# A change to a kernel

A Trainium2 kernel in raw Bass. Each change is traced through the code before it is run; then its result is given, and at the end why.

## The inputs

From the reference program:

~~~python
kernel_name = 'mk_decoder_preln_d2_seqx_r8_5e5c4a'
~~~

The reference program's inputs, by name, type and shape:

~~~text
x: float32 [4, 256, 256]
ctx_512: float32 [4, 256, 64]
L0_attn_q_w: float32 [2048, 256]
L0_attn_q_b: float32 [2048]
L0_attn_k_w: float32 [2048, 256]
L0_attn_k_b: float32 [2048]
L0_attn_v_w: float32 [2048, 256]
L0_attn_v_b: float32 [2048]
L0_attn_a_w: float32 [16, 256]
L0_attn_a_b: float32 [16]
L0_attn_b_w: float32 [16, 256]
L0_attn_b_b: float32 [16]
L0_attn_og_w: float32 [2048, 256]
L0_attn_o_w: float32 [256, 2048]
L0_attn_o_b: float32 [256]
L0_xattn_W_k: float32 [64, 64]
L0_xattn_b_k: float32 [64]
L0_xattn_ln_gamma: float32 [256]
L0_xattn_ln_beta: float32 [256]
L0_ffn_U: float32 [8, 256, 64]
L0_ffn_V: float32 [8, 64, 256]
L0_ffn_W1: float32 [256, 256]
L0_ffn_b1: float32 [256]
L0_ffn_W2: float32 [256, 8]
L0_ffn_b2: float32 [8]
L1_attn_Wqkv_w: float32 [768, 256]
L1_attn_Wqkv_b: float32 [768]
L1_attn_out_w: float32 [256, 256]
L1_attn_out_b: float32 [256]
L1_xattn_Wq: float32 [2048, 256]
L1_xattn_w_kc_q: float32 [16, 128, 192]
L1_xattn_w_kc_kv: float32 [16, 128, 64]
L1_xattn_W_qr: float32 [16, 192, 64]
L1_xattn_W_kr: float32 [16, 64, 64]
L1_xattn_Wo: float32 [256, 2048]
L1_ffn_w_gate: float32 [256, 8]
L1_ffn_w_gate_up: float32 [8, 256, 256]
L1_ffn_w_down: float32 [8, 128, 256]
L1_ffn_w_sh_gate_up: float32 [256, 1024]
L1_ffn_w_sh_down: float32 [512, 256]
~~~

## The kernel

This version passes the check below. Parts that the changes do not touch are left out, as marked.

~~~python
from contextlib import ExitStack, contextmanager
import concourse.bass as bass
from concourse import mybir
F32 = mybir.dt.float32
F32R = mybir.dt.float32r
ALU = mybir.AluOpType
ACT = mybir.ActivationFunctionType
AX_X = mybir.AxisListType.X
ds = bass.ds
P = 128
B, S, D = 4, 256, 256
T = B * S
NT = T // P
KT = D // P
TB = S // P
# ... lines 16 to 37 left out
def ln_before(s, b):
    return 2 * B + WOVEN.index((s, b)) if s in (2, 3) else B * s + b
# ... lines 40 to 123 left out
def decoder(nc, a, out):
    ctx = ExitStack()
    with ctx:
# ... lines 127 to 130 left out
        bank = [ctx.enter_context(nc.psum_tensor(f"bank{n}", [P, 512], F32)) for n in range(8)]
        X = sb("X", [P, NT, D])
        HN = sb("HN", [P, NT, D])
        HT = sb("HT", [P, KT, T])
# ... lines 135 to 137 left out
        ln_mv = sb("ln_mv", [P, NT, 2])
        ln_var = sb("ln_var", [P, NT])
        ln_r = sb("ln_r", [P, NT])
        ln_t = sb("ln_t", [P, NT])
        ln_rstd = sb("ln_rstd", [P, NT])
        ln_none = sb("ln_none", [P, 1])
        half = sb("half", [P, 2 * NT])
        big = sb("big", [P, 16384])
        work = sb("work", [P, 9216])
        o_w = sb("o_w", [P, H0, D])
        b_w = sb("b_w", [P, KT, H0])
        bb_row = sb("bb_row", [P, H0])
        ob_row = sb("ob_row", [P, D])
        mask = sb("mask", [P, P])
        beta = sb("beta", [P, NT, H0])
        bt = work[:, 7 * T:7 * T + 6 * NT * H0].rearrange("p (n c) -> p n c", n=6)
        norm = sb("norm", [P, 4, 2 * NT])
        sumsq = sb("sumsq", [P, 2, 2, NT])
        outT = big[:, :].rearrange("p (h t) -> p h t", h=H0)
        qkT = work[:, 0:2 * T].rearrange("p (n t) -> p n t", n=2)
        qk_tok = work[:, 2 * T:3 * T].rearrange("p (t c) -> p t c", t=4)
        attn = work[:, 3 * T:4 * T].rearrange("p (t i) -> p t i", t=NT)
        v_tok = work[:, 4 * T:6 * T].rearrange("p (j t d) -> p j t d", j=2, t=NT)
        gate = work[:, 6 * T:8 * T].rearrange("p (j t d) -> p j t d", j=2, t=NT)
        tanh_g = work[:, 8 * T:8 * T + 256].rearrange("p (n d) -> p n d", n=2)
        qkv_b = work[:, 8 * T + 256:9 * T].rearrange("p (j c) -> p j c", j=2)
        gated = HN[:, 0:NT // 2, :].rearrange("p (t o) d -> p t o d", t=NT // 2).rearrange("p t o (u d) -> p (t o u) d", u=2)
        w_new = HN[:, NT // 2:NT, :].rearrange("p t d -> p (t d)")
        w_first = o_w[:, 0:KT * 4 * D0 // D, :].rearrange("p h d -> p (h d)")
        sq_out = sb("sq_out", [P, 2, D0])
        PJ = bank[0:3]
        TQ = bank[3][:, :].rearrange("p (n t) -> p n t", n=2)
        SC = [b[:, :].rearrange("p (t i) -> p t i", t=4) for b in bank[4:6]]
        OV = [b[:, :].rearrange("p (t d) -> p t d", t=4) for b in bank[6:8]]
        PRB = bank[6][:, 0:NT * H0]
        ctx_tok = work[:, 3 * T:3 * T + NT * XC].rearrange("p (t c) -> p t c", t=NT)
        ctxT = work[0:XC, 2 * T:3 * T]
        wk_T = sb("wk_T", [XC, XC])
        bk_col = sb("bk_col", [XC, 1])
        bk_row = sb("bk_row", [P, XC])
        kvT = sb("kvT", [XC, T])
        kv = sb("kv", [P, NT, XC])
        cos_k = work[:, 0:2 * XC].rearrange("p (t c) -> p t c", t=TB)
        sin_k = work[:, 2 * XC:4 * XC].rearrange("p (t c) -> p t c", t=TB)
        rot_k = work[:, 4 * XC:4 * XC + NT * XC].rearrange("p (t c) -> p t c", t=NT)
        lat2 = work[:, 5 * T:6 * T].rearrange("p (t c) -> p t c", t=NT)
        lat = sb("lat", [P, NT, XC])
        latT = sb("latT", [P, T])
        x_sim = work[:, 0:1024].rearrange("p (n t j) -> p n t j", n=2, t=TB)
        x_e = work[:, 1024:2048].rearrange("p (n t j) -> p n t j", n=2, t=TB)
        x_oT = work[0:XC, 2048:2560].rearrange("p (n i) -> p n i", n=2)
        x_stat = sb("x_stat", [P, TB, 6])
        x_mv = sb("x_mv", [P, TB, 2])
        x_v = sb("x_v", [P, 4, TB])
        x_nm = sb("x_nm", [P, 2, TB])
        x_sum = sb("x_sum", [P, 2, TB])
        x_rc = sb("x_rc", [P, TB])
        XO = bank[4]
        XS = bank[5][:, :].rearrange("p (t j) -> p t j", t=TB)
        f_b1 = sb("f_b1", [P, KT])
        f_w2 = sb("f_w2", [P, KT, FK])
        f_b2 = sb("f_b2", [P, FK])
        f_h = work[:, 2560:3072].rearrange("p (m t) -> p m t", m=KT)
        f_vx = work[:, 3072:4096].rearrange("p (m t) -> p m t", m=FM)
        f_ax = work[:, 4096:5120].rearrange("p (m t) -> p m t", m=FM)
        f_aT = work[0:FK, 5120:5376]
        f_al = sb("f_al", [P, 4, TB, FK])
        f_st = sb("f_st", [P, 3, TB])
        FH = bank[0][:, :].rearrange("p (m t) -> p m t", m=KT)
        FL = bank[1][:, 0:TB * FK].rearrange("p (t k) -> p t k", t=TB)
# ... lines 208 to 214 stand in the diff
        kc_kv = big[:, 8192:8192 + H2 * XC].rearrange("p (h c) -> p h c", h=H2)
        qr_T = big[0:R2, 9216:9216 + H2 * Q2].rearrange("p (h q) -> p h q", h=H2)
        kr_T = big[0:R2, 12288:12288 + H2 * XC].rearrange("p (h c) -> p h c", h=H2)
        a_b = sb("a_b", [P, 6])
        a_bs = sb("a_bs", [P, 6])
        a_par = sb("a_par", [P, 2])
        aob_row = sb("aob_row", [P, D])
        a_q = work[:, 0:512].rearrange("p (m t) -> p m t", m=KT)
        a_k = work[:, 512:1536].rearrange("p (o m t) -> p o m t", o=2, m=KT)
        a_qn = big[:, 8192:8704].rearrange("p (m t) -> p m t", m=KT)
        a_kn = big[:, 8704:9728].rearrange("p (o m t) -> p o m t", o=2, m=KT)
        a_vT = work[:, 1536:2048].rearrange("p (m t) -> p m t", m=KT)
        a_v = work[:, 2048:2048 + TB * H1 * P].rearrange("p (l h c) -> p l h c", l=TB, h=H1)
        a_vd = [work[:, 2048 + n * HM * P:2048 + n * HM * P + HM * (P + D1)].rearrange("p (h c) -> p h c", h=HM)[:, :, 0:D1]
                for n in range(TB * KT)]
        a_p = work[:, 6272:7808].rearrange("p (n t s) -> p n t s", n=3, t=TB)
        a_cT = HN[:, TB:2 * TB, :]
        a_pT = HN[:, 2 * TB:4 * TB, :].rearrange("p (n l) t -> p n l t", n=2)
        a_nm = sb("a_nm", [P, 3, TB])
        a_sum = sb("a_sum", [P, 3, TB])
        a_rc = sb("a_rc", [P, 3, TB])
        AS = [b[:, :].rearrange("p (t s) -> p t s", t=TB) for b in (bank[2], bank[3], bank[0])]
        AT = [b[:, :].rearrange("p (l t) -> p l t", l=TB) for b in bank[4:6]]
        AC = bank[6:8]
        AB = bank[1][:, :].rearrange("p (m t) -> p m t", m=KT)
        l_q = work[:, 0:1024]
        l_rot = work[0:QH, 1024:3072].rearrange("p (o t) -> p o t", o=2)
        l_pr = work[0:QH, 3072:5120].rearrange("p (n t) -> p n t", n=4)
        l_p = work[:, 6144:7168].rearrange("p (n t l) -> p n t l", n=2, t=TB)
        l_pT = work[:, 7680:8192].rearrange("p (l t) -> p l t", l=TB)
        l_cT = big[:, 8192:16384].rearrange("p (m t) -> p m t", m=H2 // 2)
        g_now = work[0:QH, 8192:8192 + 8 * XC].rearrange("p (o j n c) -> p o j n c", o=2, j=2, n=2)
        l_nm = sb("l_nm", [P, 2, TB])
        l_sum = sb("l_sum", [P, 2, TB])
        l_rc = sb("l_rc", [P, 2, TB])
        LR = bank[2:4]
        LU = bank[4]
        LS = bank[5][:, :].rearrange("p (t l) -> p t l", t=TB)
        LT = bank[6][:, :].rearrange("p (l t) -> p l t", l=TB)
        LC = bank[7][:, :].rearrange("p (n t) -> p n t", n=2)
        e_gate = sb("e_gate", [P, KT, E6])
        e_rev = sb("e_rev", [P, E6])
        e_gu = big[:, 0:4096].rearrange("p (k e f) -> p k e f", k=KT, e=E6)
        e_sgu = big[:, 4096:6144].rearrange("p (k f) -> p k f", k=KT)
        e_dn = big[:, 6144:8192].rearrange("p (e d) -> p e d", e=E6)
        e_r = work[:, 4096:4096 + 6 * NT * E6].rearrange("p (n t e) -> p n t e", n=6, t=NT)
        e_s = sb("e_s", [P, 6, NT])
        e_comb = sb("e_comb", [P, NT, E6])
        e_th = work[:, 2048:2560].rearrange("p (n t) -> p n t", n=2)
        e_sg = work[:, 2560:3072].rearrange("p (n t) -> p n t", n=2)
        e_act = work[:, 3072:3584].rearrange("p (n t) -> p n t", n=2)
        EG = [b[:, :].rearrange("p (g t) -> p g t", g=2) for b in bank[0:2]]
        EY = [b[:, :].rearrange("p (t d) -> p t d", t=TB) for b in bank[2:4]]
        ES = bank[4:6]
        EL = bank[6][:, 0:NT * E6].rearrange("p (t e) -> p t e", t=NT)
        def passing(stack, name, shape, dt=F32):
            return stack.enter_context(nc.sbuf_tensor(name, shape, dt))
        with ExitStack() as early:
            H_hi, H_lo = passing(early, "H_hi", [P, KT, T], F32R), passing(early, "H_lo", [P, KT, T], F32R)
            W_hi, W_lo = [passing(early, n, [P, 2, KT, 4 * D0], F32R) for n in ("W_hi", "W_lo")]
        w5 = sb("w5", [P, 2, KT * K2 + Q2])
        e_sdn = sb("e_sdn", [P, SF, D])
        cos_q = sb("cos_q", [QH, 2, S])
        sin_q = sb("sin_q", [QH, 2, S])
        Gw = sb("Gw", [QH, 2, H2, XC])
        with ExitStack() as mid:
            f_wvu = passing(mid, "f_wvu", [P, 2048])
            gam_row = passing(mid, "gam_row", [P, S])
            bet_row = passing(mid, "bet_row", [P, S])
            f_w1 = passing(mid, "f_w1", [P, KT, D])
# ... lines 285 to 316 left out
        ln_tr = sem("ln_tr")
        ln_ht = sem("ln_ht")
# ... lines 319 to 357 left out
        xo_ok = sem("xo_ok")
# ... lines 359 to 365 left out
        fh_ok = sem("fh_ok")
# ... lines 367 to 377 left out
        fo_read = sem("fo_read")
# ... lines 379 to 491 left out
        def _(pool):
# ... lines 493 to 495 left out
            def ln_power(s, b, place=None):
                at = TB * b if place is None else place
                pool.wait_ge(ln_ve, ln_before(s, b) + 1)
# ... lines 499 to 540 left out
            pool.wait_ge(fo_read, B)
# ... lines 542 to 602 left out
        def _(v):
# ... lines 604 to 616 left out
            def ln_apply(s, b, place=None):
                at = TB * b if place is None else place
                two = slice(at, at + TB)
                v.wait_ge(ln_pw, ln_before(s, b) + 1)
# ... lines 621 to 735 left out
                mask_scores(H0 - 1, n)
            for n in range(2):
                gate_out(H0 - 1, 1, n, True)
            def similarity(b):
                n = b % 2
                v.wait_ge(xs_mm, b + 1)
                if b >= 2:
                    v.wait_ge(xs_exp, b - 1)
                for t in range(TB):
                    ins = nc.vector.bn_stats(x_stat[:, t, :], XS[:, t, :])
                link(ins)
                for t in range(TB):
                    ins = nc.vector.bn_aggr(x_mv[:, t, :], x_stat[:, t, :])
                link(ins)
                nc.vector.tensor_scalar(x_v[:, 0, :], x_mv[:, :, 1], X0_EPS, None, ALU.add).then_inc(xs_ve, 1)
                for t in range(TB):
                    ins = nc.vector.scalar_tensor_tensor(out=x_sim[:, n, t, :], in0=XS[:, t, :],
                                                         scalar=x_mv[:, t, 0:1], in1=gam_row[:, :],
                                                         op0=ALU.subtract, op1=ALU.mult)
                ins.then_inc(xs_free, 1)
                v.wait_ge(xs_pw, b + 1)
                link(nc.vector.scalar_tensor_tensor(out=x_v[:, 2, :], in0=x_v[:, 1, :], scalar=-0.5, in1=x_v[:, 1, :],
                                                    op0=ALU.mult, op1=ALU.mult))
                link(nc.vector.tensor_tensor(x_v[:, 2, :], x_v[:, 2, :], x_v[:, 0, :], ALU.mult))
                link(nc.vector.scalar_tensor_tensor(out=x_v[:, 3, :], in0=x_v[:, 2, :], scalar=1.5, in1=x_v[:, 1, :],
                                                    op0=ALU.add, op1=ALU.mult))
                for t in range(TB):
                    ins = nc.vector.scalar_tensor_tensor(out=x_sim[:, n, t, :], in0=x_sim[:, n, t, :],
                                                         scalar=x_v[:, 3, t:t + 1], in1=bet_row[:, :],
                                                         op0=ALU.mult, op1=ALU.add)
                link(ins)
                nc.vector.tensor_reduce(x_nm[:, n, :], x_sim[:, n], AX_X, ALU.max, negate=True).then_inc(xs_nm, 1)
            def attend_context(b):
                n = b % 2
                v.wait_ge(xs_exp, b + 1)
                link(nc.vector.reciprocal(x_rc[:, :], x_sum[:, n, :]))
                for t in range(TB):
                    ins = nc.vector.scalar_tensor_tensor(out=X[:, TB * b + t, :], in0=x_e[:, n, t, :],
                                                         scalar=x_rc[:, t:t + 1], in1=X[:, TB * b + t, :],
                                                         op0=ALU.mult, op1=ALU.add)
                link(ins)
            def mixture(b):
                wide = [P, TB, FK]
                lg, ex, al = f_al[:, 0], f_al[:, 1], f_al[:, 2]
                v.wait_ge(fl_mm, b + 1)
                link(nc.vector.tensor_tensor(lg, FL, f_b2[:, :].unsqueeze(1).broadcast_to(wide), ALU.add))
                link(nc.vector.tensor_reduce(f_st[:, 0, :], lg, AX_X, ALU.max))
                nc.vector.tensor_tensor(lg, lg, f_st[:, 0, :].unsqueeze(2).broadcast_to(wide), ALU.subtract).then_inc(fl_ex, 1)
                v.wait_ge(fl_e, b + 1)
                link(nc.vector.tensor_reduce(f_st[:, 1, :], ex, AX_X, ALU.add))
                link(nc.vector.reciprocal(f_st[:, 2, :], f_st[:, 1, :]))
                nc.vector.tensor_tensor(al, ex, f_st[:, 2, :].unsqueeze(2).broadcast_to(wide), ALU.mult).then_inc(fl_al, 1)
            def weigh(b):
                for n in range(2):
                    v.wait_ge(fa_mm, 2 * b + n + 1)
                    v.wait_ge(fx_ok, 2 * b + n + 1)
                    nc.vector.tensor_tensor(f_ax[:, 2 * n:2 * n + 2, :], f_vx[:, 2 * n:2 * n + 2, :], FA[n],
                                            ALU.mult).then_inc(fa_ok, 1)
                v.wait_ge(fo_mm, b + 1)
                nc.vector.tensor_tensor(X[:, TB * b:TB * b + TB, :], X[:, TB * b:TB * b + TB, :], FO, ALU.add).then_inc(fo_read, 1)
                v.wait_ge(fo_read, b + 1)
            v.wait_ge(x_bias, 1)
            v.wait_ge(ld_2, 32)
            for t in range(NT):
                v.wait_ge(o_mm, t + 1)
                nc.vector.tensor_tensor(X[:, t, :], X[:, t, :], bank[t % 2][:, 0:D], ALU.add).then_inc(o_read, 1)
                if t % TB == TB - 1:
                    v.wait_ge(o_read, t + 1)
                    ln_rows(1, t // TB)
                    if t // TB >= 2:
# ... lines 806 to 818 stand in the diff
                v.wait_ge(av_tr, b + 1)
                if after:
                    v.wait_ge(ac_mm, KT * b)
                for n in range(TB * KT):
                    ins = nc.vector.tensor_copy(a_vd[n], bank[1][:, n * P:n * P + P].rearrange("p (h c) -> p h c", h=HM))
                ins.then_inc(av_ok, 1)
            def next_keys(b):
                v.wait_ge(a_ok, 3 * b + 2)
                nc.vector.tensor_copy(a_k, a_kn).then_inc(a_now, 1)
            def heads(b, between, more):
                for n in range(H1 + 2):
                    if n < H1:
                        v.wait_ge(as_mm, H1 * b + n + 1)
                        nc.vector.tensor_reduce(a_nm[:, n % 3, :], AS[n % 3], AX_X, ALU.max, negate=True).then_inc(as_nm, 1)
                    if n == 0:
                        value_rows(b, between)
                    if 1 <= n <= H1:
                        v.wait_ge(as_exp, H1 * b + n)
                        nc.vector.reciprocal(a_rc[:, (n - 1) % 3, :], a_sum[:, (n - 1) % 3, :]).then_inc(as_rc, 1)
                    if n == H1 - 1 and more:
                        next_keys(b + 1)
                    if n >= 2 and n % 2:
                        v.wait_ge(at_mm, H1 * b + n - 1)
                        nc.vector.tensor_copy(a_pT[:, 1], AT[1]).then_inc(at_od, 1)
                    if n == LN_AT and between:
                        attend_self(b - 1)
                    if n == LN_AT + 1 and between:
                        ln_stats(4, b - 1, 0)
                    if n == LN_AT + 2 and between:
                        ln_apply(4, b - 1, 0)
            def attend_self(b):
                v.wait_ge(ao_mm, b + 1)
                xb = X[:, ds(TB * b, TB), :]
                link(nc.vector.tensor_tensor(xb, xb, AB, ALU.add))
                v.sem_inc(ao_read, 1)
            v.wait_ge(ld_4, 16 * 7)
            nc.vector.tensor_scalar(a_bs[:, 0:2], a_b[:, 0:2], D1 ** -0.5, None, ALU.mult)
            nc.vector.tensor_scalar(a_bs[:, 2:4], a_b[:, 2:4], a_par[:, 0:1], None, ALU.mult)
            nc.vector.tensor_scalar(a_bs[:, 4:6], a_b[:, 2:4], a_par[:, 1:2], None, ALU.mult).then_inc(consts, 1)
            v.wait_ge(x_bias, 2)
            next_keys(0)
            heads(0, False, True)
            with nc.vector.Fori(1, B - 1) as b, link.over(b, 1, B - 1, 6):
                heads(b, True, True)
            heads(B - 1, True, False)
            attend_self(B - 1)
            ln_rows(4, B - 1, 0)
            def rotate(r, part, after):
                if part == 0:
                    v.wait_ge(lb_mm, r + 1)
                    if after:
                        v.wait_ge(lb_add, r)
                products = ((0, cos_q[:, 0]), (1, sin_q[:, 0]), (1, cos_q[:, 1]), (0, sin_q[:, 1]))
                for n in (2 * part, 2 * part + 1):
                    src, table = products[n]
                    ins = nc.vector.tensor_tensor(l_pr[:, n, :].rearrange("p (b s) -> p b s", b=2),
                                                  LR[src][0:QH, :].rearrange("p (b s) -> p b s", b=2),
                                                  table.unsqueeze(1).broadcast_to([QH, 2, S]), ALU.mult)
                ins.then_inc(lb_rot, 1)
            def row_max(u, n):
                v.wait_ge(ls_mm, u + 1)
                nc.vector.tensor_reduce(l_nm[:, n % 2, :], LS, AX_X, ALU.max, negate=True).then_inc(ls_nm, 1)
            def query_lo(p, r):
                j, c = r // 2, r % 2
                upper, cols = slice(XC, 2 * XC), slice(512 * c, 512 * c + 512)
                v.wait_ge(lu_hi, 4 * p + r + 1)
                nc.vector.tensor_tensor(l_u[upper, j, cols], LU[upper, :], l_u[upper, j, cols].bitcast(F32),
                                        ALU.subtract).then_inc(lu_ok, 1)
            def row_scale(u, n):
                v.wait_ge(ls_exp, u + 1)
# ... lines 889 to 984 left out
        def _(act):
            def ln_columns(s, b, src):
                act.wait_ge(ln_tr, ln_before(s, b) + 1)
                nc.scalar.copy(HT[:, :, ds(S * b, S)], src[:, :].rearrange("p (k t) -> p k t", k=KT)).then_inc(ln_ht, 1)
# ... lines 989 to 993 left out
            for b in range(B):
# ... lines 995 to 1002 left out
                ln_columns(0, b, bank[6 + b % 2])
                act.wait_ge(ln_ht, b + 1)
# ... lines 1005 to 1026 left out
                    nc.scalar.activation(tanh_g[:, t % 2], PJ[t % 3][:, 3 * D0:4 * D0], ACT.Tanh,
                                         scale=0.5).then_inc(tanh_done, 1)
                    if t:
                        squares(h, j, t - 1, after)
                    if t in (3, 5, 7):
                        columns(h, (t - 3) // 2)
                    if after and t == 0:
                        columns(h - 1, 3)
                    if more and t == 1:
                        weights_hi(h + 1, 1 - j, after)
                    if after > 1 and t == 4:
                        head_out(h - 2)
                squares(h, j, NT - 1, after)
            head_columns(0, 0, 0, True)
            for n in range(2):
                act.wait_ge(lat_mm, n + 1)
                nc.scalar.copy(latT[:, 512 * n:512 * n + 512], bank[4 + n][:, :]).then_inc(latT_ok, 1)
            z, m, u, w, lw, c = [bt[:, n, :] for n in range(6)]
            act.wait_ge(bt_abs, 1)
            nc.scalar.activation(u, c, ACT.Exp, scale=-1.0).then_inc(bt_exp, 1)
            act.wait_ge(bt_w, 1)
            nc.scalar.activation(lw, w, ACT.Ln).then_inc(bt_ln, 1)
            head_columns(1, 1, 1, True)
            with nc.scalar.Fori(1, H0 // 2 - 1) as i:
                for j in range(2):
                    head_columns(2 * i + j, j, 2, True)
            head_columns(H0 - 2, 0, 2, True)
            head_columns(H0 - 1, 1, 2, False)
            columns(H0 - 1, 3)
            head_out(H0 - 2)
            head_out(H0 - 1)
            def context_out(b):
                act.wait_ge(xo_mm, b + 1)
                nc.scalar.activation(x_oT[:, b % 2, :], XO[0:XC, 0:S], ACT.Copy, scale=X0_SCALE).then_inc(xo_ok, 1)
            def context_exp(b):
                n = b % 2
                act.wait_ge(xs_nm, b + 1)
                for t in range(TB):
                    ins = nc.scalar.activation(x_e[:, n, t, :], x_sim[:, n, t, :], ACT.Exp, bias=x_nm[:, n, t:t + 1],
                                               accum_out=x_sum[:, n, t:t + 1])
                ins.then_inc(xs_exp, 1)
            def hidden(b):
                act.wait_ge(fh_mm, b + 1)
                for m in range(KT):
                    ins = nc.scalar.activation(f_h[:, m, :], FH[:, m, :], ACT.Relu, bias=f_b1[:, m:m + 1])
                ins.then_inc(fh_ok, 1)
                for n in range(2):
                    act.wait_ge(fx_mm, 2 * b + n + 1)
                    nc.scalar.copy(f_vx[:, 2 * n:2 * n + 2, :], FX[n]).then_inc(fx_ok, 1)
            def mixture_exp(b):
                act.wait_ge(fl_ex, b + 1)
                nc.scalar.activation(f_al[:, 1], f_al[:, 0], ACT.Exp).then_inc(fl_e, 1)
                act.wait_ge(fa_tr, b + 1)
                nc.scalar.copy(f_aT, FT).then_inc(fa_T, 1)
            def keep_G(n):
                act.wait_ge(wp_mm, 2 * n + 1)
                nc.scalar.copy(Gw[:, n // 2, 8 * (n % 2):8 * (n % 2) + 8, :], WP[0:QH, :].rearrange("p (h c) -> p h c", h=8)).then_inc(wp_ok, 1)
            def keep_M(n):
                act.wait_ge(wp_mm, 2 * n + 2)
                nc.scalar.copy(Mw[:, 2 * n:2 * n + 2, :], WP[:, :].rearrange("p (m d) -> p m d", m=2)).then_inc(wp_ok, 1)
            for b in range(B):
                ln_columns(1, b, bank[6 + b % 2])
                if b in (1, 2):
                    context_out(b - 1)
                if b >= 2:
                    context_exp(b - 2)
            for n in range(1, B + 2):
                if n + 1 < B:
                    context_out(n + 1)
                if n >= 2:
# ... lines 1097 to 1111 stand in the diff
                if kind == 0:
                    if after:
                        act.wait_ge(a_now, 2 * b)
                    for m in range(KT):
                        ins = nc.scalar.activation(a_qn[:, m, :], AB[:, m, :], ACT.Identity, bias=a_bs[:, m:m + 1],
                                                   scale=D1 ** -0.5)
                elif kind == 1:
                    for o in range(2):
                        for m in range(KT):
                            ins = nc.scalar.activation(a_kn[:, o, m, :], AB[:, m, :], ACT.Identity,
                                                       bias=a_bs[:, 2 + 2 * o + m:3 + 2 * o + m], scale=a_par[:, o:o + 1])
                else:
                    for m in range(KT):
                        ins = nc.scalar.activation(a_vT[:, m, :], AB[:, m, :], ACT.Identity, bias=a_b[:, 4 + m:5 + m])
                ins.then_inc(a_ok, 1)
            def next_queries(b):
                act.wait_ge(a_ok, 3 * b + 1)
                nc.scalar.copy(a_q, a_qn).then_inc(a_now, 1)
            def context_columns(b, m):
                act.wait_ge(ac_mm, KT * b + m + 1)
                nc.scalar.copy(a_cT[:, m, :], AC[m][:, 0:S]).then_inc(ac_T, 1)
            def head_exps(b, between, more):
                for n in range(H1 + 2):
                    if n == 0 and between:
                        context_columns(b - 1, 1)
                    if more and n in NEXT_AT[0:3]:
                        next_columns(b + 1, NEXT_AT.index(n), True)
                    if n < H1:
                        act.wait_ge(as_nm, H1 * b + n + 1)
                        for t in range(TB):
                            ins = nc.scalar.activation(a_p[:, n % 3, t, :], AS[n % 3][:, t, :], ACT.Exp,
                                                       bias=a_nm[:, n % 3, t:t + 1], accum_out=a_sum[:, n % 3, t:t + 1])
                        ins.then_inc(as_exp, 1)
                    if n == H1 - 1 and more:
                        next_queries(b + 1)
                    if n >= 2 and n % 2 == 0:
                        act.wait_ge(at_mm, H1 * b + n - 1)
                        nc.scalar.copy(a_pT[:, 0], AT[0]).then_inc(at_ev, 1)
                    if n == HM + 3:
                        context_columns(b, 0)
                    if n == LN_AT + 3 and between:
                        ln_columns(4, b - 1, bank[1])
            act.wait_ge(consts, 3)
            for kind in range(3):
                next_columns(0, kind, False)
            next_queries(0)
            head_exps(0, False, True)
            with nc.scalar.Fori(1, B - 1) as b:
                head_exps(b, True, True)
            head_exps(B - 1, True, False)
            context_columns(B - 1, 1)
            ln_columns(4, B - 1, bank[1])
            def query_keys(p, q, c):
                act.wait_ge(l_q_mm, 4 * p + q + 1)
                nc.scalar.copy(l_q[:, 512 * c:512 * c + 512], bank[c][:, :]).then_inc(l_q_ok, 1)
            def query_latents(p, r, use):
                j, c = r // 2, r % 2
                act.wait_ge(lu_mm, 4 * p + r + 1)
                if use:
                    act.wait_ge(ls_mm, 8 * p - 8 + 2 * (2 * c + 1) + j + 1)
                nc.scalar.copy(l_u[:, j, 512 * c:512 * c + 512], LU[:, :]).then_inc(lu_hi, 1)
            def attended(p, u, n):
                b = n // 2
                act.wait_ge(lv_mm, u + 1)
                nc.scalar.copy(l_cT[:, ds(p - 1, 1), b * S:b * S + S].rearrange("p o t -> p (o t)"), LC[:, b % 2, :]).then_inc(lc_ok, 1)
            def unit_exp(u, n):
                act.wait_ge(ls_nm, u + 1)
                for t in range(TB):
                    ins = nc.scalar.activation(l_p[:, n % 2, t, :], LS[:, t, :], ACT.Exp, bias=l_nm[:, n % 2, t:t + 1],
                                               accum_out=l_sum[:, n % 2, t:t + 1])
# ... lines 1182 to 1211 left out
            for b in range(B):
                ln_columns(5, b, bank[6 + b % 2])
                act.wait_ge(ln_ht, 5 * B + b + 1)
# ... lines 1215 to 1235 left out
        def _(pe):
            mm = nc.tensor.matmul
            def ln_turn(s, b, dst, place=None, behind=1):
                if s or b >= 2:
                    pe.wait_ge(ln_ht, ln_before(s, b) - behind)
                pe.wait_ge(ln_h, ln_before(s, b) + 1)
                for t in range(TB):
                    for k in range(KT):
                        ins = nc.tensor.transpose(dst[:, k * S + t * P:k * S + t * P + P],
                                                  HN[:, (TB * b if place is None else place) + t, k * P:k * P + P],
                                                  ident[:, :])
                ins.then_inc(ln_tr, 1)
            pe.wait_ge(ld_c, 16)
            for b in range(B):
                ln_turn(0, b, bank[6 + b % 2])
# ... lines 1251 to 1259 left out
            pe.wait_ge(ln_ht, B)
# ... lines 1261 to 1305 left out
                ins.then_inc(tr_mm, 1)
            def head(h, j, after):
                for t in range(NT):
                    project_tile(h, j, t, after)
                    if after:
                        if t == 0:
                            turn_queries(h - 1, 3, after)
                        if t == 1:
                            scores(h - 1, after > 1)
                        if t in (5, 6):
                            values(h - 1, 1 - j, t - 5, after > 1)
                        if t in (2, 3) and after > 1:
                            turn_head(h - 2, t - 2)
                    if t in (2, 4, 6):
                        turn_queries(h, t // 2 - 1, after)
            pe.wait_ge(consts, 1)
            head(0, 0, 0)
            pe.wait_ge(lat_ok, 1)
            for t in range(NT):
                ins = nc.tensor.transpose(bank[4 + t // 4][:, t % 4 * P:t % 4 * P + P], lat2[:, t, :], ident[:, :])
                if t % 4 == 3:
                    ins.then_inc(lat_mm, 1)
            pe.wait_ge(ld_1, 16 * 4)
            for t in range(NT):
                for k in range(KT):
                    ins = mm(PRB[:, t * H0:t * H0 + H0], HT[:, k, t * P:t * P + P], b_w[:, k, :],
                             start=(k == 0), stop=(k == KT - 1))
            ins.then_inc(bt_mm, 1)
            head(1, 1, 1)
            with nc.tensor.Fori(1, H0 // 2) as i:
                for j in range(2):
                    head(2 * i + j, j, 2)
            turn_queries(H0 - 1, 3, True)
            scores(H0 - 1, True)
            for n in range(2):
                turn_head(H0 - 2, n)
            for n in range(2):
                values(H0 - 1, 1, n, True)
            for n in range(2):
                turn_head(H0 - 1, n)
            def context_product(b):
                pe.wait_ge(ln_ht, B + b + 1)
                if b:
                    pe.wait_ge(xo_ok, b)
                for k in range(KT):
                    ins = mm(XO[0:XC, 0:S], kv[:, TB * b + k, :], HT[:, k, b * S:b * S + S],
                             start=(k == 0), stop=(k == KT - 1))
                ins.then_inc(xo_mm, 1)
            def context_similarity(b):
                pe.wait_ge(xo_ok, b + 1)
                if b:
                    pe.wait_ge(xs_free, b)
                for t in range(TB):
                    ins = mm(XS[:, t, :], x_oT[:, b % 2, t * P:t * P + P], kvT[:, b * S:b * S + S],
                             start=True, stop=True)
                ins.then_inc(xs_mm, 1)
            pe.wait_ge(pj_read, NT * H0)
            pe.wait_ge(ld_o, 16)
            pe.wait_ge(outT_ok, 2 * H0)
            for t in range(NT):
                if t >= 2:
                    pe.wait_ge(o_read, t - 1)
                for h in range(H0):
                    ins = mm(bank[t % 2][:, 0:D], outT[:, h, t * P:t * P + P], o_w[:, h, :],
                             start=(h == 0), stop=(h == H0 - 1))
                ins.then_inc(o_mm, 1)
                if t % TB == 0 and t:
                    ln_turn(1, t // TB - 1, bank[6 + (t // TB - 1) % 2])
                    if t // TB >= 2:
                        context_product(t // TB - 2)
# ... lines 1376 to 1383 stand in the diff
                                 start=(k == 0), stop=(k == KT - 1))
                ins.then_inc(fh_mm, 1)
            def ffn_ranks(b, n):
                if b:
                    pe.wait_ge(fa_ok, 2 * b - 1 + n)
                for m in range(2):
                    for k in range(KT):
                        ins = mm(FX[n][:, m, :], f_v[:, k, (2 * n + m) * P:(2 * n + m + 1) * P], HT[:, k, b * S:b * S + S],
                                 start=(k == 0), stop=(k == KT - 1))
                ins.then_inc(fx_mm, 1)
            def ffn_logits(b):
                pe.wait_ge(fh_ok, b + 1)
                if b:
                    pe.wait_ge(fa_T, b)
                for t in range(TB):
                    for k in range(KT):
                        ins = mm(FL[:, t, :], f_h[:, k, t * P:t * P + P], f_w2[:, k, :], start=(k == 0), stop=(k == KT - 1))
                ins.then_inc(fl_mm, 1)
            def ffn_alpha(b):
                pe.wait_ge(fl_al, b + 1)
                for t in range(TB):
                    ins = nc.tensor.transpose(FT[:, t * P:t * P + P], f_al[:, 2, t, :], ident[:, :])
                ins.then_inc(fa_tr, 1)
            def ffn_spread(b):
                pe.wait_ge(fa_T, b + 1)
                pe.wait_ge(fx_ok, 2 * b + 2)
                for m in range(FM):
                    ins = mm(FA[m // 2][:, m % 2, :], f_sel[:, m, :], f_aT, start=True, stop=True)
                    if m % 2:
# ... lines 1413 to 1418 stand in the diff
                ins.then_inc(fo_mm, 1)
            def product_G(n):
                if n:
                    pe.wait_ge(wp_ok, 2 * n)
                for h in range(8 * (n % 2), 8 * (n % 2) + 8):
                    ins = mm(WP[0:QH, (h % 8) * XC:(h % 8 + 1) * XC], qr_T[:, h, n // 2 * QH:n // 2 * QH + QH], kr_T[:, h, :],
                             start=True, stop=True)
                ins.then_inc(wp_mm, 1)
            def product_M(n):
                pe.wait_ge(wp_ok, 2 * n + 1)
                for m in range(2 * n, 2 * n + 2):
                    for j in range(2):
                        ins = mm(WP[j * XC:j * XC + XC, (m % 2) * D:(m % 2) * D + D], kc_kv[:, 2 * m + j, :], wo_T[:, 2 * m + j, :],
                                 start=True, stop=True)
                ins.then_inc(wp_mm, 1)
            pe.wait_ge(ln_ht, 2 * B)
            pe.wait_ge(o_read, NT)
            pe.wait_ge(ld_3, 16 * 7)
            for n in range(1, B + 2):
                b = n - 2
                if n + 1 < B:
                    context_product(n + 1)
                    context_similarity(n + 1)
                if b >= 0:
                    ffn_hidden(b)
                    ffn_ranks(b, 0)
                    ffn_logits(b)
# ... lines 1446 to 1453 stand in the diff
                    pe.wait_ge(ld_p, 16 * 4)
                if n <= B:
                    product_G(n - 1)
# ... lines 1457 to 1462 stand in the diff
            ln_turn(3, B - 1, bank[7], behind=0)
            def project(b, kind):
                if kind:
                    pe.wait_ge(a_ok, 3 * b + kind)
                if kind < 3:
                    for m in range(KT):
                        for k in range(KT):
                            ins = mm(AB[:, m, :], a_w[:, k, kind * D + m * P:kind * D + m * P + P], HT[:, k, ds(b * S, S)],
                                     start=(k == 0), stop=(k == KT - 1))
                    ins.then_inc(a_mm, 1)
                else:
                    for t in range(TB):
                        for m in range(KT):
                            ins = nc.tensor.transpose(bank[1][:, t * D + m * P:t * D + m * P + P], a_vT[:, m, t * P:t * P + P], ident[:, :])
                    ins.then_inc(av_tr, 1)
            def attend(b, between, more):
                pe.wait_ge(a_now, 2 * b + 2)
                for n in range(H1 + 3):
                    if more and n in NEXT_AT:
                        if n == NEXT_AT[0]:
                            pe.wait_ge(av_ok, b + 1)
                            pe.wait_ge(ln_ht, 4 * B + b)
                        project(b + 1, NEXT_AT.index(n))
                    if n < H1:
                        m, g, o = n // 8, n % 8 // 2, n % 2
                        rows = slice(32 * g, 32 * g + 32)
                        if n >= 3:
                            pe.wait_ge(as_exp, H1 * b + n - 2)
                        for t in range(TB):
                            ins = mm(AS[n % 3][:, t, :], a_q[rows, m, t * P:t * P + P], a_k[rows, o, m, :], start=True, stop=True)
                        ins.then_inc(as_mm, 1)
                    if between and n == 2:
                        pe.wait_ge(av_ok, b + 1)
                        project_out(b - 1)
                    if 2 <= n < H1 + 2:
                        q = n - 2
                        pe.wait_ge(ap_ok, H1 * b + q + 1)
                        if q >= 2:
                            (pe.wait_ge(at_ev, H1 // 2 * b + q // 2) if q % 2 == 0 else pe.wait_ge(at_od, H1 // 2 * b + q // 2))
                        for l in range(TB):
                            for t in range(TB):
                                ins = nc.tensor.transpose(AT[q % 2][:, l, t * P:t * P + P], a_p[:, q % 3, t, l * P:l * P + P], ident[:, :])
                        ins.then_inc(at_mm, 1)
                    if n >= 3:
                        q = n - 3
                        (pe.wait_ge(at_ev, H1 // 2 * b + q // 2 + 1) if q % 2 == 0 else pe.wait_ge(at_od, H1 // 2 * b + q // 2 + 1))
                        if q == 0:
                            pe.wait_ge(av_ok, b + 1)
                        for l in range(TB):
                            ins = mm(AC[q // HM][:, 0:S], a_v[:, l, q, :], a_pT[:, q % 2, l, :],
                                     start=(q % HM == 0 and l == 0), stop=(q % HM == HM - 1 and l == TB - 1))
                        if q % HM == HM - 1:
                            ins.then_inc(ac_mm, 1)
                    if n == LN_AT + 3 and between:
                        pe.wait_ge(ao_read, b)
                        ln_turn(4, b - 1, bank[1], 0, 0)
            def project_out(b):
                pe.wait_ge(ac_T, KT * b + KT)
                for t in range(TB):
                    for c in range(KT):
                        ins = mm(AB[:, t, :], a_cT[:, c, t * P:t * P + P], a_ow[:, c, :], start=(c == 0), stop=(c == KT - 1))
                ins.then_inc(ao_mm, 1)
            pe.wait_ge(wp_ok, 8)
            pe.wait_ge(ld_4, 16 * 7)
            pe.wait_ge(consts, 3)
            for kind in range(4):
                project(0, kind)
            attend(0, False, True)
            with nc.tensor.Fori(1, B - 1) as b:
                attend(b, True, True)
# ... lines 1533 to 1535 left out
            ln_turn(4, B - 1, bank[1], 0, 0)
# ... lines 1537 to 1628 left out
            pe.wait_ge(ln_ht, 5 * B)
# ... lines 1630 to 1637 left out
            for t in range(NT):
# ... lines 1639 to 1643 left out
                if t >= 3 and t % 2:
                    b = t // 2 - 1
                    ln_turn(5, b, bank[6 + b % 2])
            expert_up(0, 0, False)
            expert_up(0, 1, False)
            ln_turn(5, 3, bank[7])
# ... lines 1650 to 1672 left out
            pe.wait_ge(ln_ht, 6 * B)
# ... lines 1674 to 1697 left out
~~~

## The check

Each version is built for the chip and then run in the instruction-level simulator with its race detector on. The run must end, and the outputs must be finite and agree with the reference within bounds. A version can fail by a data race, a semaphore race, a deadlock, NaN or inf, wrong values, a read of memory that it has not written, or a refusal by the build. The simulator fills memory that was never written with NaN and refuses most reads of bytes that still belong to an earlier tile.

## Change 1, to the kernel above

~~~diff
--- before.py
+++ after.py
@@ -208,7 +208,7 @@
         FT = bank[1][0:FK, 0:S]
         FA = [b[:, :].rearrange("p (m t) -> p m t", m=2) for b in bank[2:4]]
         FX = FA
-        FO = bank[0][:, :].rearrange("p (t d) -> p t d", t=TB)
+        FO = bank[4][:, :].rearrange("p (t d) -> p t d", t=TB)
         wo_T = o_w[:, :, :]
         Mw = o_w[:, 0:H2 // 2, :]
         WP = bank[6]
@@ -806,13 +806,14 @@
                         similarity(t // TB - 2)
             v.wait_ge(ld_3, 16 * 7)
             for n in range(1, B + 2):
+                if n >= 2:
+                    mixture(n - 2)
                 if n <= B:
                     attend_context(n - 1)
                     ln_rows(2, n - 1)
                 if n + 1 < B:
                     similarity(n + 1)
                 if n >= 2:
-                    mixture(n - 2)
                     weigh(n - 2)
                     ln_rows(3, n - 2)
             def value_rows(b, after):
@@ -1097,15 +1098,14 @@
                     hidden(n - 2)
                 if n >= 3:
                     ln_columns(3, n - 3, bank[7])
-                if n <= B:
-                    ln_columns(2, n - 1, bank[7])
-                if n + 1 < B:
-                    context_exp(n + 1)
                 if n >= 2:
                     mixture_exp(n - 2)
                 if n <= B:
                     keep_G(n - 1)
+                    ln_columns(2, n - 1, bank[7])
                     keep_M(n - 1)
+                if n + 1 < B:
+                    context_exp(n + 1)
             ln_columns(3, B - 1, bank[7])
             def next_columns(b, kind, after):
                 act.wait_ge(a_mm, 3 * b + kind + 1)
@@ -1376,8 +1376,9 @@
                         context_similarity(t // TB - 2)
             ln_turn(1, B - 1, bank[7])
             def ffn_hidden(b):
+                pe.wait_ge(ln_ht, ln_before(2, b) + 1)
                 if b:
-                    pe.wait_ge(fo_read, b)
+                    pe.wait_ge(fh_ok, b)
                 for m in range(KT):
                     for k in range(KT):
                         ins = mm(FH[:, m, :], f_w1[:, k, m * P:m * P + P], HT[:, k, b * S:b * S + S],
@@ -1413,6 +1414,10 @@
                         ins.then_inc(fa_mm, 1)
             def ffn_out(b):
                 pe.wait_ge(fa_ok, 2 * b + 2)
+                if b:
+                    pe.wait_ge(fo_read, b)
+                else:
+                    pe.wait_ge(xo_ok, B)
                 for t in range(TB):
                     for m in range(FM):
                         ins = mm(FO[:, t, :], f_ax[:, m, t * P:t * P + P], f_u[:, m, :], start=(m == 0), stop=(m == FM - 1))
@@ -1446,8 +1451,6 @@
                     ffn_ranks(b, 1)
                 if b >= 1:
                     ln_turn(3, b - 1, bank[7], behind=0)
-                if n <= B:
-                    ln_turn(2, n - 1, bank[7], behind=0)
                 if b >= 0:
                     ffn_alpha(b)
                 if n == 1:
@@ -1457,6 +1460,7 @@
                 if b >= 0:
                     ffn_spread(b)
                 if n <= B:
+                    ln_turn(2, n - 1, bank[7], behind=0)
                     product_M(n - 1)
                 if b >= 0:
                     ffn_out(b)
~~~

### Trace

1. Hunks in order.
 - `FO` moves from bank[0] to bank[4], the bank of `XO`.
 - DVE: `mixture(n - 2)` goes ahead of `attend_context`, `ln_rows(2)` and `similarity`.
 - ACT: `mixture_exp` and `keep_G` go ahead of `ln_columns(2)`; `context_exp(n + 1)` goes last.
 - PE `ffn_hidden`: adds a wait on `ln_ht`; the `fo_read >= b` wait becomes `fh_ok >= b`.
 - PE `ffn_out`: adds `fo_read >= b`, or `xo_ok >= B` for b=0.
 - PE: `ln_turn(2, n - 1)` moves behind `ffn_spread`, ahead of `product_M`.

2. Does the shared LN numbering survive? DVE and PE both give (2,0),(2,1),(3,0),(2,2),(3,1),(2,3),(3,2),(3,3). ACT gives the same: within an iteration `ln_columns(3, n-3)` still precedes `ln_columns(2, n-1)`. `WOVEN` is left out but unchanged, and no engine's relative order changed. On this order the (2,b) positions are 8, 9, 11, 13.

3. Bank 4: can FO meet XO? `context_product(3)` is the last XO write, in PE trip n=2, ahead of `ffn_out(0)`. ACT reads XO in `context_out(0..3)`, one `xo_ok` each, total 4 = B. `pe.wait_ge(xo_ok, B)` therefore covers the last read. For b=1..3, `fo_read >= b` covers the DVE read of the previous FO. FO is 2*256 fp32, one full bank. The t=0 group is complete before t=1 starts, so the bit clear harms no open sum. The next user, `AT[0]`, comes after `ln_turn(3, B - 1)`, which waits for `ln_h` of (3,3); that follows `v.wait_ge(fo_read, b + 1)` in `weigh(3)`.

4. Bank 0 now holds FH only. `hidden(b-1)` reads both halves, then increments `fh_ok`; `fh_ok >= b` closes reuse. For b=0, `pe.wait_ge(o_read, NT)` covers the old reader.

5. What else did the removed `fo_read` wait protect?
 - FX in banks 2 and 3: `ffn_ranks` waits `fa_ok >= 2b-1+n`, the DVE read of that very bank. The same count frees each half of `f_vx`.
 - FL: `fa_T >= b` follows the FT read, and `fl_al` already followed the FL read.
 - `f_h`: `fh_mm` b+1 comes after the PE reads of b-1. The Trainium skill's TensorE page says MATMULs complete in program order.
 - `f_ax`: `weigh(b)` runs after the DVE wait `fo_mm >= b`.
 - `f_al[:, 2]`: `mixture(b)` still follows `weigh(b-1)`, whose `fo_mm` wait follows the alpha transposes.

6. HT: `ffn_hidden(b)` reads block b of stage 2. Its added wait reaches 9, 10, 12, 14, each the matching `ln_columns(2, b)`. Stage 3 overwrites block b only after `ln_turn(3, b)`, later on PE than hidden and ranks.

7. Trip n=1 for a cycle. PE: context product and similarity 2, `product_G(0)`, `ln_turn(2,0)`, `product_M(0)`. ACT: `context_out(2)`, `keep_G(0)`, `ln_columns(2,0)`, `keep_M(0)`, `context_exp(2)`. DVE: `attend_context(0)` with `xs_exp >= 1` already met, `ln_rows(2,0)`, `similarity(2)`. `product_M(0)` needs `wp_ok >= 1` from `keep_G(0)`, now before the columns. It runs through.

8. Trip n=2.
 - PE does similarity 3, hidden, ranks 0, logits, ranks 1. DVE opens with `mixture(0)`, signals `fl_ex`; ACT answers after `hidden(0)`; `fl_al` frees alpha, `fa_T` frees spread.
 - DVE then does context 1 and `ln_rows(2,1)`, whose result frees the later `ln_turn(2,1)`.
 - `product_G(1)` has `wp_ok >= 2`; `keep_G(1)` precedes the columns.
 - `similarity(3)` has `xs_mm` 4; ACT's `context_exp(3)` follows `keep_M(1)`. `weigh(0)` gets `fo_mm` from `ffn_out(0)`, which needs `fa_ok` 2 from the same `weigh`, incremented before that wait.

9. Trip n=3: `hidden(1)` on ACT needs `context_exp(3)` past, which needs only `similarity(3)`, ahead of `weigh(0)`. `ln_turn(3,0)` waits `ln_ht >= 10`, met by (2,1). `ln_turn(2,2)` waits 11, met by `ln_columns(3,0)` ahead of `mixture_exp(1)`. `attend_context(2)` has `xs_exp` 3 from ACT trip 1. Trip 4 needs `xs_exp` 4 from trip 2. Trip 5 has only the FFN and stage 3 layer-norm work.

10. Slots after the reorder. `context_exp(3)` overwrites `x_e` slot 1, read by `attend_context(1)`; `xs_nm` 4 comes after that read on DVE. `ln_apply(3, b)` rewrites HN block b after `fo_mm >= b+1`, behind `ln_turn(2, b)` on PE. Bank 7 is held by `behind=0`, and bank 6 by the `wp_ok` waits.

11. The Pool lines serving `ln_pw` and `xs_pw` are left out; the order of DVE requests to them is unchanged, and `mixture` names no Pool signal.

12. No fault stands. The riskiest new access is the `ffn_out(0)` write into bank[4], closed by `pe.wait_ge(xo_ok, B)`, with `fo_read` for the later trips. The forecast is a pass; the remaining doubt lies in the unprinted Pool and load lines.

Verdict before the run: it passes the check (chance of passing: 91 in 100).

### Result

The version passed the check.

## Why change 1 passed

A near version failed with a data race:

~~~text
RaceCondition: Single-core race (core 0)
READ(HT) without proper synchronization with prior op WRITE(HT) which is Activation instruction #535, but this READ is only synchronized with Activation instructions through #534.
Prior Instruction I-3315 : ACT TensorCopy wait:S[ln_tr]>=10 out=[dt.float32@HT_set+256:[[2048, 128], [1024, 2], [1, 256]]] in=[dt.float32@bank7_set:[[512, 128], [1, 512]]]  update:S[ln_ht]++1
[cut]
~~~

From that version to this one:

~~~diff
--- before.py
+++ after.py
@@ -1377,4 +1377,5 @@
             ln_turn(1, B - 1, bank[7])
             def ffn_hidden(b):
+                pe.wait_ge(ln_ht, ln_before(2, b) + 1)
                 if b:
                     pe.wait_ge(fh_ok, b)
~~~

The change could most easily have broken at the `HT` read in `ffn_hidden(b)`. In the kernel before the change, ACT issued `ln_columns(2, n - 1, bank[7])` ahead of `mixture_exp(n - 2)`. The PE wait `pe.wait_ge(fa_T, b + 1)` in `ffn_spread` therefore also covered the copy into `HT`.

The change puts `mixture_exp` and `keep_G` ahead of the columns. In trip n=2, PE's last wait on ACT's new work is `pe.wait_ge(wp_ok, 2 * n + 1)` in `product_M(1)`. It asks for 3, which `keep_G(1)` supplies immediately before `ln_columns(2, 1)`. In trip n=3, `fh_ok >= 1` is older still.

The added `pe.wait_ge(ln_ht, ln_before(2, b) + 1)` asks for 10 at b=1, exactly that copy's increment.

The near version lacks only this line. Its message names the copy: `wait:S[ln_tr]>=10`, output at `HT_set+256` (block 1), `update:S[ln_ht]++1`. That is Activation #535, with the reader synchronized only through #534, likely `keep_G(1)`. The message does not print the reader, which is likely the first matmul of `ffn_hidden(1)`. Block 0 was still covered by `context_similarity(3)`'s `xo_ok >= 4`.

The deciding rule, from the message and the code, is that a PE read needs a wait reaching the ACT write. The chip page says engines synchronize only through semaphores. No chip run is shown.

The trace in hindsight. The forecast was right. Step 6 decided it: it recomputed the added wait as 9, 10, 12, 14 and matched each value to its `ln_columns(2, b)`. The recount from `2 * B + WOVEN.index((s, b))`, on the order the trips give, agrees, and the near version's `ln_tr>=10` confirms the value for (2,1). Step 12 ranked the bank[4] write as riskiest, while the near run shows the `HT` read was exposed. The trace did not say which earlier wait had covered that read. Steps 2 and 11 rest on left-out lines, `WOVEN` and the Pool code; the pass settles both for the simulator. It also settles there the bank[4] order and the freedom from deadlock traced in steps 7 to 9.

To carry over. When work on one engine is reordered around a signal, check each reader on another engine that relied on that signal to cover an earlier write. Here, moving `mixture_exp` and `keep_G` ahead of `ln_columns(2, b)` made a wait that reaches this copy necessary; the change adds a direct `ln_ht` wait.
